# A change to a kernel

A Trainium2 kernel in raw Bass. Each change is traced through the code before it is run; then its result is given, and at the end why.

## The inputs

From the reference program:

~~~python
kernel_name = 'mk_adaln_ffn_d1_seqx_r2_033c92'
~~~

The reference program's inputs, by name, type and shape:

~~~text
x: float32 [32, 128, 2048]
condB_codebook: float32 [32]
L0_cond_weight: float32 [2048, 2048]
L0_cond_scale_log: float32 [2048, 16, 1]
L0_cond_lora_A: float32 [64, 2048]
L0_cond_lora_B: float32 [2048, 64]
L0_ffn_W_base: float32 [2048, 2048]
L0_ffn_b_base: float32 [2048]
L0_ffn_A_w: float32 [16, 2048]
L0_ffn_B_w: float32 [2048, 16]
L0_ffn_router_w: float32 [8, 2048]
L0_ffn_cores: float32 [8, 16, 16]
~~~

## The kernel

This version passes the check below.

~~~python
import numpy as np
from contextlib import ExitStack
import concourse.bass as bass
import concourse.mybir as mybir
F32 = mybir.dt.float32
F32R = mybir.dt.float32r
I32 = mybir.dt.int32
U8 = mybir.dt.uint8
ALU = mybir.AluOpType
ACT = mybir.ActivationFunctionType
AXX = mybir.AxisListType.X
D = 2048
H = D // 2
NB = 16
NQ = 2 * NB
NT = 32
NE = 8
NR = 16
XW = NE + NR
DX = D + XW
NC = 32
NJ = NC - 1
NP = 6
NV = NJ - NP
SPARE_AT = (0, 3, 9, 13, 17, 21)
CUT = (0, 384, 768, 1152, 1664, DX)
NCH = 5
GROW = float(2.0 ** 100)
FULL = 255.0
GROUP = (2, 3, 4, 4, 3)
NG = len(GROUP)
FIRST = tuple(sum(GROUP[:g]) for g in range(NG + 1))
GC_BEFORE = tuple(NCH * sum(n - 1 for n in GROUP[1:max(g, 1)]) for g in range(NG))
LAST = NG - 1
N0 = GROUP[0]
NMAX = max(GROUP)
LOOK0, LOOK = 1, 2
RAW = 2 * NMAX + 3
HIGH = 2 * NMAX
NM = 3
NS = NB * NCH
RING = 6
AHEAD = 3
ACT_CHUNKS, DVE_CHUNKS = (0, 2), (1, 3, 4)
PER_SLOT = tuple(len(range(p, NT, 3)) for p in range(3))
PER_RING = tuple(len(range(r, NS, RING)) for r in range(RING))
HOME = (2, 2, 0, 0, 1, 1)
RELEASED = (NS - 4, NS - 2, NS)
DIRECT = 4
QUAD = ((1, 4), (5, 4), (9, 4), (13, 3))
NDELTA = 16 * len(QUAD)
COMPUTE = (
    "es", "bk", "pd", "dl", "wg", "n", "neg", "mk", "mp", "ac", "tm", "pp", "cl", "ws", "we", "wh", "wl",
    "row", "g0", "hi", "lo", "used", "gc", "gh", "gl", "xh", "xl", "mc", "ea", "ed",
    "bw0", "bshi", "bs", "cr0", "s1", "s0", "m4", "mf", "m5", "e4", "ef", "e5",
    "mx", "nm", "ex", "sm", "rc", "pr", "z", "pz", "zt", "pm", "mh", "ml",
)
LOADS = (
    "sl", "lb", "cb", "id", "lf", "la0", "la1", "ds0", "ds1", "dq0", "dq1", *(f"w{r}" for r in range(RAW)), "r0", "r1", "r2",
    *(f"k{r}" for r in range(RING)), "x0", "x1", "x2", "pi0", "pi1", "pi2", "po0", "po1", "po2", "os0", "os1", "os2",
    "bw", "bb", "cr",
)
def group_of(b):
    return next(g for g in range(NG) if FIRST[g] <= b < FIRST[g + 1])
def units(q):
    for j in range(NV):
        yield ("unit", q, j)
        if j == 8 and q not in (2 * b for b in FIRST):
            yield ("split", q - 1)
    yield ("effect", q)
def startup():
    for q in range(2 * N0 + LOOK0):
        for j in range(NV):
            yield ("unit", q, j)
            if j == 7 and 0 < q <= 2 * N0:
                yield ("rows", q - 1)
            if j == 4 and 3 <= q <= 2 * N0 and q % 2:
                yield ("rows_out", (q - 3) // 2)
            if j == 12 and q == 2 * N0:
                yield ("x_first", 0)
        yield ("effect", q)
    yield ("rows_out", N0 - 1)
def weights_of(g, ahead):
    late = [ev for ev in ahead if ev[0] == "split"]
    ahead = [ev for ev in ahead if ev[0] != "split"]
    done = 0
    for s in range(NS):
        yield ("slot", g, s)
        if s % NB == NB - 1:
            yield ("chunk_out", g, s // NB)
        if s == NS - 10:
            yield ("x_first", g)
        goal = max(done, min(len(ahead), len(ahead) * (s + 1) // (NS - 6)))
        yield from ahead[done:goal]
        done = goal
    yield from late
def tokens_of(g, rest):
    done = 0
    for t in range(NT):
        for c in range(NCH):
            yield ("chunk", g, t, c)
            goal = max(done, min(len(rest), len(rest) * (NCH * t + c + 1) // (NT * NCH - 10)))
            yield from rest[done:goal]
            done = goal
    yield ("split", 2 * FIRST[g + 2] - 1)
    yield ("close", g)
def last_tokens():
    for t in range(-1, NT):
        yield ("step", t)
        if t + 1 < NT:
            yield ("route", t + 1)
        if t < 0:
            yield ("turn", 0)
            yield ("mix", 0)
            continue
        for c in range(NCH - 1):
            yield ("last", t, c)
            if c == 1 and t + 1 < NT:
                yield ("turn", t + 1)
            if c == 2 and t + 1 < NT:
                yield ("mix", t + 1)
        yield ("rest", t)
def walk():
    yield from startup()
    ready = 2 * N0 + LOOK0
    for g in range(NG):
        if g:
            ready = 2 * FIRST[g + 1] + (LOOK if g < LAST else 0)
            yield from weights_of(g, [ev for q in range(2 * FIRST[g + 1], ready) for ev in units(q)])
        if g < LAST:
            yield from tokens_of(g, [ev for q in range(ready, 2 * FIRST[g + 2]) for ev in units(q)])
    yield from last_tokens()
class Room:
    def __init__(self, nc, ctx):
        self.nc = nc
        self.top = -(-nc.sbuf_base // 32) * 32
        raw = [self.space(H * 4) for _ in range(RAW)]
        self.wr = [self.put(f"wr{r}", at, H) for r, at in enumerate(raw)]
        self.wl = [self.put(f"wl{r}", at, H, F32R) for r, at in enumerate(raw)]
        self.wh = [self.take(f"wh{r}", H, F32R) for r in range(HIGH)]
        self.gh = [self.take(f"gh{k}", DX, F32R) for k in range(NMAX)]
        at_gh, at_gl = self.top - DX * 4, self.top + (NMAX - 1) * DX * 4
        self.gl = [self.take(f"gl{k}", DX, F32R) for k in range(NMAX)]
        self.la = [self.put(f"la{k}", at_gh + 2048 * k, 512) for k in range(2)]
        self.lf = self.put("lf", at_gh + 4096, 128)
        self.ds = [self.put(f"ds{k}", at_gl + 4096 * k, H) for k in range(2)]
        at_x = [self.space(NMAX * 512) for _ in range(3)]
        self.xw = [self.put(f"xw{p}", at, NMAX * 128) for p, at in enumerate(at_x)]
        self.xl = [self.put(f"xl{p}", at, NMAX * 128, F32R) for p, at in enumerate(at_x)]
        self.xh = [self.take(f"xh{p}", NMAX * 128, F32R) for p in range(3)]
        at_p = [self.space(DX * 4) for _ in range(3)]
        self.part = [self.put(f"part{p}", at, DX) for p, at in enumerate(at_p)]
        self.rows = [self.put(f"rows{p}", at, DX) for p, at in enumerate(at_p)]
        at_k = [at_p[HOME[r]] + (r % 2) * 4096 for r in range(RING)]
        self.kw = [self.put(f"kw{r}", at, 512) for r, at in enumerate(at_k)]
        self.kl = [self.put(f"kl{r}", at, 512, F32R) for r, at in enumerate(at_k)]
        self.kh = [self.put(f"kh{r}", at + 2048, 512, F32R) for r, at in enumerate(at_k)]
        at_dl = self.top
        self.dl = [self.take(f"dl{k}", H) for k in range(2)]
        at_pp = self.top
        self.pp = self.take("pp", H)
        self.tm = self.take("tm", H)
        self.mk = [self.take(f"mk{k}", H, U8) for k in range(NM)]
        self.mp = [self.take(f"mp{k}", H, U8) for k in range(2)]
        at_lb = self.top
        self.lb = self.take("lb", H)
        self.sc = self.take("sc", NB * NB)
        self.rs = self.take("rs", NB * NB)
        self.idn = self.take("idn", 128)
        self.cb = self.take("cb", NC)
        self.cn = self.take("cn", NC)
        self.u = self.take("u", NC + 1)
        self.th = self.take("th", NJ)
        self.bj = self.take("bj", NJ)
        self.dj = self.take("dj", NJ)
        self.sm = self.take("sm", 2)
        assert self.top <= nc.sbuf_usable_end
        self.tmp = self.put("tmp", at_x[0], 1536)
        self.bw = self.put("bw", at_dl, D)
        self.bs = self.put("bs", at_pp, D, F32R, 96)
        self.sa = [self.put(f"sa{k}", at_lb + 512 * k, 128, F32R, 96) for k in range(3)]
        self.z = self.put("z", at_lb + 1536, 128)
        self.zt = self.put("zt", at_lb + 2048, 128)
        self.cr = self.put("cr", at_lb + 2560, 96)
        self.ex = self.put("ex", at_lb + 2944, NE)
        self.pe = self.put("pe", at_lb + 2976, NE)
        self.st = self.put("st", at_lb + 3008, 4)
        def bank(name, n=1):
            return ctx.enter_context(nc.psum_tensor(name, [128, n * 512], F32))[:]
        self.acc = bank("acc", 2)
        self.pd = bank("pd")
        self.m = [bank(f"m{c}") for c in range(NCH)]
        self.pz, self.pm, self.p5 = self.acc[:, 0:512], self.acc[:, 512:1024], self.pd
    def put(self, name, at, n, dtype=F32, rows=128):
        return self.nc.alloc_sbuf_tensor_at(name, [rows, n], dtype, offset=at)[:]
    def space(self, size):
        at = self.top
        self.top += -(-size // 32) * 32
        return at
    def take(self, name, n, dtype=F32):
        return self.put(name, self.space(n * (1 if dtype is U8 else 4)), n, dtype)
def grouped(t, a):
    return t.rearrange("p (a i) -> p a i", a=a)
def per_group(t, g0, n):
    return t[:, g0:g0 + n].unsqueeze(2).to_broadcast([128, n, 128])
def width(c):
    return CUT[c + 1] - CUT[c]
def cols(c):
    return slice(CUT[c], CUT[c + 1])
def k_landed(g, s):
    return 16 * ((g - 1) * PER_RING[s % RING] + s // RING + 1)
def slot_round(g, t):
    return 16 * (g * PER_SLOT[t % 3] + t // 3 + 1)
def wait_consumed(e, S, q):
    g = group_of(q // 2)
    if g == 0:
        e.wait_ge(S["row"], NB * (q // 2 + 1))
    else:
        e.wait_ge(S["used"], NS * g)
def wait_evacuated(e, S, g, t, c):
    if g == 0 and c in ACT_CHUNKS:
        e.wait_ge(S["ea"], len(ACT_CHUNKS) * t + ACT_CHUNKS.index(c) + 1)
    elif g == 0:
        e.wait_ge(S["ed"], len(DVE_CHUNKS) * t + DVE_CHUNKS.index(c) + 1)
    else:
        e.wait_ge(S["ed"], len(DVE_CHUNKS) * NT + NCH * NT * (g - 1) + NCH * t + c + 1)
def delta_places():
    places = {(0, 1): ("direct", 2), (0, 3): ("direct", 3)}
    places.update({(0, 5 + n): ("delta", n) for n in range(16)})
    late = [(q, j) for q in range(2 * N0 + 1, NQ) for j in (3, 9, 15, 21)]
    places.update({at: ("delta", 16 + n) for n, at in zip(range(NDELTA - 16), late)})
    return places
DELTA_AT = delta_places()
def raw_of(q):
    return q % RAW
def high_of(q):
    return q % HIGH
LOG2E, LN2H, LN2L = 1.4426950408889634, 0.693359375, -2.12194440054690581e-4
EXP = (1.0 / 40320, 1.0 / 5040, 1.0 / 720, 1.0 / 120, 1.0 / 24, 1.0 / 6, 0.5, 1.0, 1.0)
def scale_steps(e, R, S):
    s, kf, r, p2 = R.tmp[:, 0:256], R.tmp[:, 256:512], R.tmp[:, 512:768], R.tmp[:, 768:1024]
    k1, k2 = R.tmp[:, 1024:1280].bitcast(I32), R.tmp[:, 1280:1536].bitcast(I32)
    es = S["es"]
    e.wait_ge(S["sl"], 16)
    yield e.tensor_scalar(s, R.sc, 100.0, -110.0, ALU.min, ALU.max).then_inc(es, 1)
    e.wait_ge(es, 1)
    yield e.tensor_scalar(k2, s, LOG2E, None, ALU.mult).then_inc(es, 1)
    e.wait_ge(es, 2)
    yield e.tensor_copy(kf, k2).then_inc(es, 1)
    e.wait_ge(es, 3)
    yield e.scalar_tensor_tensor(r, kf, -LN2H, s, ALU.mult, ALU.add).then_inc(es, 1)
    e.wait_ge(es, 4)
    yield e.scalar_tensor_tensor(r, kf, -LN2L, r, ALU.mult, ALU.add).then_inc(es, 1)
    e.wait_ge(es, 5)
    yield e.tensor_scalar(p2, r, EXP[0], EXP[1], ALU.mult, ALU.add).then_inc(es, 1)
    e.wait_ge(es, 6)
    yield e.tensor_tensor(p2, p2, r, ALU.mult).then_inc(es, 1)
    for n, c in enumerate(EXP[2:-1]):
        e.wait_ge(es, 7 + n)
        yield e.scalar_tensor_tensor(p2, p2, c, r, ALU.add, ALU.mult).then_inc(es, 1)
    e.wait_ge(es, 13)
    yield e.tensor_scalar(p2, p2, EXP[-1], None, ALU.add).then_inc(es, 1)
    e.wait_ge(es, 14)
    yield e.tensor_scalar(k1, k2, 1, None, ALU.arith_shift_right).then_inc(es, 1)
    e.wait_ge(es, 15)
    yield e.tensor_tensor(k2, k2, k1, ALU.subtract).then_inc(es, 1)
    for n, k in enumerate((k1, k2)):
        e.wait_ge(es, 16 + 2 * n)
        yield e.tensor_scalar(k, k, 127.0, None, ALU.add).then_inc(es, 1)
        e.wait_ge(es, 17 + 2 * n)
        yield e.tensor_scalar(k, k, 23, None, ALU.logical_shift_left).then_inc(es, 1)
    e.wait_ge(es, 20)
    yield e.tensor_tensor(p2, p2, R.tmp[:, 1024:1280], ALU.mult).then_inc(es, 1)
    e.wait_ge(es, 21)
    yield e.tensor_tensor(R.sc, p2, R.tmp[:, 1280:1536], ALU.mult).then_inc(es, 1)
    e.wait_ge(es, 22)
    yield e.reciprocal(R.rs[:, 0:NB], R.sc[:, 0:NB]).then_inc(es, 1)
    yield e.reciprocal(R.rs[:, NB:], R.sc[:, NB:]).then_inc(es, 1)
SCALE_FIRST, SCALE_READY = 23, 24
def book_steps(e, R, S):
    cb, cn, th, dj, sm, u = R.cb, R.cn, R.th, R.dj, R.sm, R.u
    bk = S["bk"]
    e.wait_ge(S["cb"], 16)
    yield e.tensor_scalar(cn, cb, -1.0, None, ALU.mult).then_inc(bk, 1)
    e.wait_ge(bk, 1)
    yield e.tensor_tensor(cn, cn, cb, ALU.max).then_inc(bk, 1)
    e.wait_ge(bk, 2)
    yield e.tensor_reduce(sm[:, 0:1], cn, AXX, ALU.max).then_inc(bk, 1)
    e.wait_ge(bk, 3)
    yield e.tensor_scalar(sm[:, 0:1], sm[:, 0:1], 1e-8, None, ALU.max).then_inc(bk, 1)
    e.wait_ge(bk, 4)
    yield e.reciprocal(sm[:, 1:2], sm[:, 0:1]).then_inc(bk, 1)
    e.wait_ge(bk, 5)
    yield e.tensor_scalar(cn, cb, sm[:, 1:2], None, ALU.mult).then_inc(bk, 1)
    e.wait_ge(bk, 6)
    yield e.tensor_tensor(th, cn[:, 0:NJ], cn[:, 1:NC], ALU.add).then_inc(bk, 1)
    e.wait_ge(bk, 7)
    yield e.tensor_scalar(th, th, 0.5, None, ALU.mult).then_inc(bk, 1)
    yield e.tensor_tensor(dj, cn[:, 1:NC], cn[:, 0:NJ], ALU.subtract).then_inc(bk, 1)
    e.wait_ge(bk, 9)
    yield e.tensor_scalar(dj, dj, 1.0 / FULL, None, ALU.mult).then_inc(bk, 1)
    yield e.memset(u[:, 0:1], -3e38).then_inc(bk, 1)
    yield e.memset(u[:, NC:NC + 1], 3e38).then_inc(bk, 1)
    for n, g in enumerate((16, 8, 4, 2, 1)):
        m = NC // (2 * g)
        e0, e1 = g, g + 2 * g * (m - 1) + 1
        e.wait_ge(bk, 12 + 2 * n)
        yield e.tensor_tensor(u[:, e0:e1:2 * g], th[:, e0 - 1:e1 - 1:2 * g], u[:, e0 - g:e1 - g:2 * g],
                              ALU.max).then_inc(bk, 1)
        e.wait_ge(bk, 13 + 2 * n)
        yield e.tensor_tensor(u[:, e0:e1:2 * g], u[:, e0:e1:2 * g], u[:, e0 + g:e1 + g:2 * g],
                              ALU.min).then_inc(bk, 1)
    e.wait_ge(bk, 22)
    yield e.tensor_scalar(R.bj, u[:, 1:NC], -GROW, None, ALU.mult).then_inc(bk, 1)
BOOK_READY = 23
def sync_program(e, R, S, io, part, delta, out):
    def raw(q):
        b, h = q // 2, q % 2
        if q >= RAW:
            wait_consumed(e, S, q - RAW)
        e.dma_start(R.wr[raw_of(q)], io["w"][b][:, h * H:(h + 1) * H]).then_inc(S[f"w{raw_of(q)}"], 16)
    def lora(Q):
        first, n = QUAD[Q]
        if Q >= 2:
            e.wait_ge(S["pd"], DIRECT + 16 * (Q - 1))
        e.dma_start(R.la[Q % 2][:, 0:128 * n], io["la"][:, 128 * first:128 * (first + n)]).then_inc(S[f"la{Q % 2}"], 16)
    def delta_out(n):
        ot, p = n % 16, n // 2 % 2
        first, many = QUAD[n // 16]
        e.wait_ge(S["dl"], DIRECT + n + 1)
        e.dma_start(delta[first:first + many, :, (ot - 1) * 128:(ot + 1) * 128].rearrange("b p i -> p b i"),
                    R.ds[p][:, 0:256 * many].rearrange("p (b i) -> p b i", b=many)).then_inc(S[f"ds{p}"], 16)
    def delta_in(q):
        b, h = q // 2, q % 2
        pairs = 8 * ((b - 1) // 4) + 4 * h + 4
        for p in range(2):
            e.wait_ge(S[f"ds{p}"], 16 * (pairs // 2))
        e.wait_ge(S["we"], q - 1)
        e.dma_start(R.dl[q % 2], delta[b, :, h * H:(h + 1) * H]).then_inc(S[f"dq{q % 2}"], 16)
    def row(r):
        if r >= 3:
            e.wait_ge(S["row"], r - 2)
        e.dma_start(R.rows[r % 3], io["wb"][r % NB]).then_inc(S[f"r{r % 3}"], 16)
    def weight(g, s):
        r, c, t = s % RING, s // NB, s % NB
        if s >= RING:
            e.wait_ge(S["used"], NS * (g - 1) + s - RING + 1)
        else:
            p = HOME[r]
            e.wait_ge(S[f"po{p}"], 16 * g * PER_SLOT[p])
        e.dma_start(R.kw[r][:, 0:width(c)], io["wb"][t][:, cols(c)]).then_inc(S[f"k{r}"], 16)
    def load_x(g, t):
        if t >= 3 and g < LAST:
            e.wait_ge(S["mc"], NCH * (NT * g + t - 2))
        elif t >= 3:
            e.wait_ge(S["mf"], 4 * (t - 2))
        elif g:
            e.wait_ge(S["mc"], NCH * NT * g)
        a, n = FIRST[g] * 128, GROUP[g] * 128
        e.dma_start(R.xw[t % 3][:, 0:n], io["x"][t][:, a:a + n]).then_inc(S[f"x{t % 3}"], 16)
    def load_part(g, t):
        if t < 3:
            e.wait_ge(S["used"], NS * (g - 1) + RELEASED[t])
        elif g < LAST:
            e.wait_ge(S[f"po{t % 3}"], slot_round(g, t - 3))
        else:
            e.wait_ge(S[f"os{t % 3}"], 16 * (t // 3))
        e.dma_start(R.part[t % 3], part[t]).then_inc(S[f"pi{t % 3}"], 16)
    def store_part(g, t):
        for c in range(NCH):
            wait_evacuated(e, S, g, t, c)
        e.dma_start(part[t], R.part[t % 3]).then_inc(S[f"po{t % 3}"], 16)
    def store_out(t):
        e.wait_ge(S["ef"], 4 * t + 4)
        e.wait_ge(S["e5"], t + 1)
        e.dma_start(out[t], R.part[t % 3][:, 0:D]).then_inc(S[f"os{t % 3}"], 16)
    e.dma_start(R.sc, io["sl"]).then_inc(S["sl"], 16)
    e.dma_start(R.lb, io["lb"]).then_inc(S["lb"], 16)
    e.dma_start(R.lf, io["la"][:, 0:128]).then_inc(S["lf"], 16)
    e.dma_start(R.cb, io["cb"].partition_broadcast(128)).then_inc(S["cb"], 16)
    raw(0)
    raw(1)
    lora(0)
    e.dma_start(R.idn, io["id"]).then_inc(S["id"], 16)
    for q in range(2, 2 * N0 + 1):
        raw(q)
    for r in range(3):
        row(r)
    lora(1)
    for ev in walk():
        what, at = ev[0], ev[1:]
        if what == "unit":
            q, j = at
            if j == 0 and 2 * N0 < q + 1 < NQ:
                raw(q + 1)
            if at in DELTA_AT:
                kind, n = DELTA_AT[at]
                if kind == "delta" and n % 2:
                    delta_out(n)
                if kind == "delta" and n % 16 == 15 and n // 16 + 2 < len(QUAD):
                    lora(n // 16 + 2)
            if j == 5 and 1 <= q < NQ - 1:
                delta_in(q + 1)
            if at == (1, 12):
                e.wait_ge(S["es"], SCALE_READY)
                load_x(0, 0)
                load_x(0, 1)
        elif what == "rows":
            for r in range(8 * at[0] + 3, min(8 * at[0] + 11, NB * N0)):
                row(r)
        elif what == "slot":
            g, s = at
            if s + RING < NS:
                weight(g, s + RING)
            if s == NS - 20:
                load_x(g, 0)
                load_x(g, 1)
            if s == NS - 5:
                load_part(g, 0)
            if s == NS - 3:
                load_part(g, 1)
            if s == NS - 1:
                load_part(g, 2)
        elif what == "chunk":
            g, t, c = at
            if c == 0:
                if t + 2 < NT:
                    load_x(g, t + 2)
                if t:
                    store_part(g, t - 1)
            if c == 3 and g and t and t + 2 < NT:
                load_part(g, t + 2)
            if t == NT - 1 and c == 1:
                for s in range(4):
                    weight(g + 1, s)
        elif what == "close":
            store_part(at[0], NT - 1)
            weight(at[0] + 1, 4)
            weight(at[0] + 1, 5)
        elif what == "split" and at[0] == NQ - 1:
            e.wait_ge(S["bw0"], 1)
            for k in (0, 32, 64):
                e.dma_start(R.bw[k:k + NR, :], io["bw"]).then_inc(S["bw"], 16)
            for k in (0, 64):
                e.dma_start(R.bw[k + NR:k + NR + 1, :], io["b"]).then_inc(S["bb"], 16)
            e.wait_ge(S["cr0"], 1)
            for k in (0, 32, 64):
                e.dma_start(R.cr[:, k:k + NR], io["cores"]).then_inc(S["cr"], 16)
        elif what == "step":
            t = at[0]
            if 0 <= t < NT - 2:
                load_x(LAST, t + 2)
            if t >= 1:
                store_out(t - 1)
        elif what == "last" and at[1] == 2 and 1 <= at[0] < NT - 2:
            load_part(LAST, at[0] + 2)
    store_out(NT - 1)
    for p in range(3):
        e.wait_ge(S[f"os{p}"], 16 * PER_SLOT[p])
def tensor_program(e, R, S):
    def direct(h, r):
        if h == r == 0:
            e.wait_ge(S["lb"], 16)
            e.wait_ge(S["lf"], 16)
        else:
            e.wait_ge(S["dl"], 2 * h + r)
        for k in range(4):
            ot = (4 * r + k) * 128
            done = e.matmul(R.pd[:, k * 128:(k + 1) * 128], R.lb[64 * h:64 * h + 64, ot:ot + 128],
                            R.lf[64 * h:64 * h + 64, :], start=True, stop=True)
        done.then_inc(S["pd"], 1)
    def delta(n):
        Q, h, ot = n // 16, n % 16 // 8, n % 8 * 128
        if n % 16 == 0:
            e.wait_ge(S[f"la{Q % 2}"], 16 * (Q // 2 + 1))
        e.wait_ge(S["dl"], DIRECT + n)
        w = 128 * QUAD[Q][1]
        e.matmul(R.pd[:, 0:w], R.lb[64 * h:64 * h + 64, ot:ot + 128], R.la[Q % 2][64 * h:64 * h + 64, 0:w],
                 start=True, stop=True).then_inc(S["pd"], 1)
    def own(b, c):
        return CUT[c] <= b * 128 < CUT[c + 1]
    def one(bank, b, c):
        o = b * 128 - CUT[c]
        return e.matmul(bank[:, o:o + 128], R.idn, R.idn, start=False, stop=True)
    def rows(q):
        b, h = q // 2, q % 2
        e.wait_ge(S["we"], q + 1)
        for t in range(8 * h, 8 * h + 8):
            r = NB * b + t
            e.wait_ge(S[f"r{r % 3}"], 16 * (r // 3 + 1))
            for c in range(NCH):
                if t == 0 and b:
                    e.wait_ge(S["lo"], NCH * (b - 1) + c + 1)
                done = e.matmul(R.m[c][:, 0:width(c)], R.wr[raw_of(q)][:, (t % 8) * 128:(t % 8 + 1) * 128],
                                R.rows[r % 3][:, cols(c)], start=t == 0, stop=t == NB - 1 and not own(b, c))
            done.then_inc(S["row"], 1)
        if h:
            if b == 0:
                e.wait_ge(S["id"], 16)
            one(R.m[next(c for c in range(NCH) if own(b, c))], b,
                next(c for c in range(NCH) if own(b, c))).then_inc(S["g0"], 1)
    def slot(g, s):
        c, t, n = s // NB, s % NB, GROUP[g]
        if s == 0:
            e.wait_ge(S["wl"], 2 * FIRST[g + 1] - 2 * N0)
        e.wait_ge(S["gl"], NS * (g - 1) + s + 1)
        h, w = t // 8, width(c)
        for i in range(n):
            b, v = FIRST[g] + i, c * n + i
            q = 2 * b + h
            bank = R.m[v % NCH]
            if t == 0:
                if v < NCH:
                    wait_evacuated(e, S, g - 1, NT - 1, v)
                else:
                    e.wait_ge(S["lo"], NCH * FIRST[g] + v - NCH + 1)
            at = slice((t % 8) * 128, (t % 8 + 1) * 128)
            high, low = R.wh[high_of(q)][:, at], R.wl[raw_of(q)][:, at]
            kh, kl = R.kh[s % RING][:, 0:w], R.kl[s % RING][:, 0:w]
            e.matmul(bank[:, 0:w], high, kh, start=t == 0, stop=False)
            e.matmul(bank[:, 0:w], high, kl, start=False, stop=False)
            done = e.matmul(bank[:, 0:w], low, kh, start=False, stop=t == NB - 1 and not own(b, c))
            if t == NB - 1 and own(b, c):
                done = one(bank, b, c)
            if i == n - 1:
                done.then_inc(S["used"], 1)
            elif t == NB - 1:
                done.then_inc(S["gc"], 1)
    def product(g, t, c, stop):
        n, w = GROUP[g], width(c)
        for k in range(n):
            at = slice(k * 128, (k + 1) * 128)
            xh, xl = R.xh[t % 3][:, at], R.xl[t % 3][:, at]
            gh, gl = R.gh[k][:, cols(c)], R.gl[k][:, cols(c)]
            e.matmul(R.m[c][:, 0:w], xh, gh, start=k == 0, stop=False)
            e.matmul(R.m[c][:, 0:w], xh, gl, start=False, stop=False)
            done = e.matmul(R.m[c][:, 0:w], xl, gh, start=False, stop=stop and k == n - 1)
        return done
    def ready(g, t, c):
        if t == 0:
            n = GROUP[g]
            if g == 0:
                e.wait_ge(S["lo"], NCH * (n - 1) + c + 1)
            else:
                e.wait_ge(S["lo"], NCH * FIRST[g] + max(NCH * (n - 1) + c, c * n + n - 1) + 1)
    def chunk(g, t, c):
        if c == 0:
            e.wait_ge(S["xl"], NT * g + t + 1)
        ready(g, t, c)
        if t:
            wait_evacuated(e, S, g, t - 1, c)
        product(g, t, c, True).then_inc(S["mc"], 1)
    def route(t):
        e.wait_ge(S["xl"], NT * LAST + t + 1)
        ready(LAST, t, NCH - 1)
        if t:
            e.wait_ge(S["e4"], t)
        product(LAST, t, NCH - 1, True).then_inc(S["m4"], 1)
    def low(bank, t, c, start):
        c0, c1 = CUT[c], min(CUT[c + 1], D)
        return e.matmul(bank[:, 0:c1 - c0], R.sa[t % 3], R.bs[:, c0:c1], start=start, stop=True)
    def last(t, c):
        ready(LAST, t, c)
        if t:
            e.wait_ge(S["ef"], 4 * (t - 1) + c + 1)
        product(LAST, t, c, False)
        if c == 0:
            e.wait_ge(S["ml"], t + 1)
            if t == 0:
                e.wait_ge(S["bs"], 1)
        low(R.m[c], t, c, False).then_inc(S["mf"], 1)
    def rest(t):
        if t:
            e.wait_ge(S["e5"], t)
        else:
            e.wait_ge(S["dl"], DIRECT + NDELTA)
        low(R.p5, t, NCH - 1, True).then_inc(S["m5"], 1)
    def turn(t):
        e.wait_ge(S["z"], t + 1)
        if t:
            e.wait_ge(S["zt"], t)
        else:
            e.wait_ge(S["cl"], NQ)
        e.transpose(R.pz[:, 0:128], R.z, R.idn).then_inc(S["pz"], 1)
    def mix(t):
        e.wait_ge(S["zt"], t + 1)
        if t:
            e.wait_ge(S["ml"], t)
        else:
            e.wait_ge(S["cr"], 48)
        e.matmul(R.pm[0:96, 0:128], R.cr, R.zt, start=True, stop=True).then_inc(S["pm"], 1)
    direct(0, 0)
    direct(0, 1)
    for ev in walk():
        what, at = ev[0], ev[1:]
        if what == "unit":
            q, j = at
            if at in DELTA_AT:
                kind, n = DELTA_AT[at]
                if kind == "direct":
                    direct(n // 2, n % 2)
                else:
                    delta(n)
        elif what == "rows":
            rows(*at)
        elif what == "slot":
            slot(*at)
        elif what == "chunk":
            chunk(*at)
        elif what == "route":
            route(*at)
        elif what == "turn":
            turn(*at)
        elif what == "mix":
            mix(*at)
        elif what == "last":
            last(*at)
        elif what == "rest":
            rest(*at)
def scalar_program(e, R, S):
    def direct(h, r):
        e.wait_ge(S["pd"], 2 * h + r + 1)
        e.activation(R.dl[h][:, r * 512:(r + 1) * 512], R.pd, ACT.Copy, scale=0.5).then_inc(S["dl"], 1)
    def delta(n):
        p, ot, many = n // 2 % 2, n % 2 * 128, QUAD[n // 16][1]
        e.wait_ge(S["pd"], DIRECT + n + 1)
        if n >= 4 and n % 2 == 0:
            e.wait_ge(S[f"ds{p}"], 16 * (n // 4))
        e.activation(R.ds[p][:, 0:256 * many].rearrange("p (b i) -> p b i", b=many)[:, :, ot:ot + 128],
                     R.pd[:, 0:128 * many].rearrange("p (b i) -> p b i", b=many), ACT.Copy,
                     scale=0.5).then_inc(S["dl"], 1)
    def unit(q, j):
        k, w = NV * q + j, R.wr[raw_of(q)]
        if j == 0:
            e.wait_ge(S["n"], q + 1)
            if q == 0:
                e.wait_ge(S["bk"], BOOK_READY)
        if k >= NM:
            e.wait_ge(S["ac"], k - NM + 1)
        e.activation(R.mk[k % NM], w, ACT.Identity, bias=R.bj[:, j:j + 1], scale=GROW).then_inc(S["mk"], 1)
        if j == 1:
            if q:
                e.wait_ge(S["cl"], q)
            e.activation(R.acc, w, ACT.Copy, scale=-1.0).then_inc(S["neg"], 1)
        if j in SPARE_AT:
            i = SPARE_AT.index(j)
            k = NP * q + i
            if k >= 2:
                e.wait_ge(S["tm"], k - 1)
            e.activation(R.mp[k % 2], w, ACT.Identity, bias=R.bj[:, NV + i:NV + i + 1], scale=GROW).then_inc(S["mp"], 1)
    def split(q):
        e.wait_ge(S["we"], q + 1)
        if q - HIGH >= 2 * N0:
            wait_consumed(e, S, q - HIGH)
        e.activation(R.wh[high_of(q)], R.wr[raw_of(q)], ACT.Copy).then_inc(S["wh"], 1)
    def weight(g, s):
        r, w = s % RING, width(s // NB)
        e.wait_ge(S[f"k{r}"], k_landed(g, s))
        e.activation(R.kh[r][:, 0:w], R.kw[r][:, 0:w], ACT.Copy).then_inc(S["gh"], 1)
    def rows_out(b):
        e.wait_ge(S["g0"], b + 1)
        for c in range(NCH):
            e.activation(R.gh[b][:, cols(c)], R.m[c][:, 0:width(c)], ACT.Copy).then_inc(S["hi"], 1)
    def chunk_out(g, c):
        n = GROUP[g]
        for i in range(n):
            v = c * n + i
            if i < n - 1:
                e.wait_ge(S["gc"], GC_BEFORE[g] + c * (n - 1) + i + 1)
            else:
                e.wait_ge(S["used"], NS * (g - 1) + NB * (c + 1))
            e.activation(R.gh[i][:, cols(c)], R.m[v % NCH][:, 0:width(c)], ACT.Copy).then_inc(S["hi"], 1)
    def split_x(g, t):
        n = GROUP[g] * 128
        e.wait_ge(S[f"x{t % 3}"], slot_round(g, t))
        e.activation(R.xh[t % 3][:, 0:n], R.xw[t % 3][:, 0:n], ACT.Copy).then_inc(S["xh"], 1)
    def evacuate(t, c):
        if t >= 3 and c == ACT_CHUNKS[0]:
            e.wait_ge(S[f"po{t % 3}"], slot_round(0, t - 3))
        e.wait_ge(S["mc"], NCH * t + c + 1)
        e.activation(R.part[t % 3][:, cols(c)], R.m[c][:, 0:width(c)], ACT.Copy).then_inc(S["ea"], 1)
    def low_weights():
        e.wait_ge(S["bw"], 48)
        e.wait_ge(S["bb"], 32)
        e.wait_ge(S["cl"], NQ)
        e.wait_ge(S["pp"], NP * NQ)
        e.activation(R.bs, R.bw[0:96, :], ACT.Copy).then_inc(S["bshi"], 1)
    def exps(t):
        e.wait_ge(S["nm"], t + 1)
        e.activation(R.ex, R.part[t % 3][:, D + NR:DX], ACT.Exp, bias=R.st[:, 1:2], scale=1.0).then_inc(S["ex"], 1)
    def turn(t):
        e.wait_ge(S["pz"], t + 1)
        if t:
            e.wait_ge(S["pm"], t)
        e.activation(R.zt, R.pz[:, 0:128], ACT.Copy).then_inc(S["zt"], 1)
    def mix(t):
        e.wait_ge(S["pm"], t + 1)
        if t == 0:
            e.wait_ge(S["s0"], 3)
        if t >= 3:
            e.wait_ge(S["m5"], t - 2)
        for k in (0, 32, 64):
            e.activation(R.sa[t % 3][k:k + NR, :], R.pm[k:k + NR, 0:128], ACT.Copy).then_inc(S["mh"], 1)
    direct(0, 0)
    direct(0, 1)
    for ev in walk():
        what, at = ev[0], ev[1:]
        if what == "unit":
            q, j = at
            unit(q, j)
            if at in DELTA_AT:
                kind, n = DELTA_AT[at]
                if kind == "direct":
                    direct(n // 2, n % 2)
                else:
                    delta(n)
        elif what == "rows_out":
            rows_out(*at)
        elif what == "split":
            split(*at)
        elif what == "slot":
            g, s = at
            if s + AHEAD < NS:
                weight(g, s + AHEAD)
            if g == LAST and s == 20:
                low_weights()
        elif what == "chunk_out":
            chunk_out(*at)
        elif what == "x_first":
            split_x(at[0], 0)
            if at[0] == LAST:
                split_x(LAST, 1)
        elif what == "chunk":
            g, t, c = at
            if c == 0 and t + 1 < NT:
                split_x(g, t + 1)
            if g == 0 and (c - 1) in ACT_CHUNKS:
                evacuate(t, c - 1)
            if t == NT - 1 and c == 3:
                weight(g + 1, 0)
                weight(g + 1, 1)
        elif what == "close":
            weight(at[0] + 1, 2)
        elif what == "route":
            exps(*at)
        elif what == "turn":
            turn(*at)
        elif what == "mix":
            mix(*at)
        elif what == "last":
            t, c = at
            if c == 2 and t + 2 < NT:
                split_x(LAST, t + 2)
def vector_program(e, R, S):
    scales, book = scale_steps(e, R, S), book_steps(e, R, S)
    for _ in range(max(SCALE_READY, BOOK_READY)):
        next(scales, None)
        next(book, None)
    def unit(q, j):
        k = NV * q + j
        e.wait_ge(S["mk"], k + 1)
        if j == 0:
            e.wait_ge(S["neg"], q + 1)
        else:
            e.wait_ge(S["ac"], k)
        e.scalar_tensor_tensor(R.acc, R.mk[k % NM], R.dj[:, j:j + 1], R.acc, ALU.mult, ALU.add).then_inc(S["ac"], 1)
        if j == NV - 1:
            e.wait_ge(S["ac"], k + 1)
            e.wait_ge(S["pp"], NP * (q + 1))
            e.scalar_tensor_tensor(R.wr[raw_of(q)], R.acc, R.cn[:, 0:1], R.pp, ALU.add, ALU.add).then_inc(S["cl"], 1)
    def low_part(k, c, bank, count):
        e.wait_ge(S["hi"], count)
        e.tensor_tensor(R.gl[k][:, cols(c)], bank[:, 0:width(c)], R.gh[k][:, cols(c)].bitcast(F32),
                        ALU.subtract).then_inc(S["lo"], 1)
    def evacuate(g, t, c):
        p = R.part[t % 3][:, cols(c)]
        if g == 0 and c in DVE_CHUNKS:
            if t >= 3 and c == DVE_CHUNKS[0]:
                e.wait_ge(S[f"po{t % 3}"], slot_round(0, t - 3))
            e.wait_ge(S["mc"], NCH * t + c + 1)
            e.tensor_copy(p, R.m[c][:, 0:width(c)]).then_inc(S["ed"], 1)
        elif g:
            if c == 0:
                e.wait_ge(S[f"pi{t % 3}"], slot_round(g - 1, t))
            e.wait_ge(S["mc"], NCH * (NT * g + t) + c + 1)
            e.tensor_tensor(p, R.m[c][:, 0:width(c)], p, ALU.add).then_inc(S["ed"], 1)
    def weight(g, s):
        r, w = s % RING, width(s // NB)
        e.wait_ge(S["gh"], NS * (g - 1) + s + 1)
        e.tensor_tensor(R.kl[r][:, 0:w], R.kw[r][:, 0:w], R.kh[r][:, 0:w].bitcast(F32),
                        ALU.subtract).then_inc(S["gl"], 1)
    def route(t):
        p, st = R.part[t % 3], R.st
        e.wait_ge(S[f"pi{t % 3}"], slot_round(LAST - 1, t))
        e.wait_ge(S["m4"], t + 1)
        e.tensor_tensor(p[:, cols(NCH - 1)], R.m[NCH - 1][:, 0:width(NCH - 1)], p[:, cols(NCH - 1)],
                        ALU.add).then_inc(S["e4"], 1)
        e.wait_ge(S["e4"], t + 1)
        e.tensor_reduce(st[:, 0:1], p[:, D + NR:DX], AXX, ALU.max).then_inc(S["mx"], 1)
        e.wait_ge(S["mx"], t + 1)
        e.tensor_scalar(st[:, 1:2], st[:, 0:1], -1.0, None, ALU.mult).then_inc(S["nm"], 1)
        e.wait_ge(S["ex"], t + 1)
        e.tensor_reduce(st[:, 2:3], R.ex, AXX, ALU.add).then_inc(S["sm"], 1)
        e.wait_ge(S["sm"], t + 1)
        e.reciprocal(st[:, 3:4], st[:, 2:3]).then_inc(S["rc"], 1)
        e.wait_ge(S["rc"], t + 1)
        e.tensor_scalar(R.pe, R.ex, st[:, 3:4], 2.0, ALU.mult, ALU.mult).then_inc(S["pr"], 1)
        e.wait_ge(S["pr"], t + 1)
        if t:
            e.wait_ge(S["pz"], t)
        e.tensor_tensor(R.z.rearrange("p (a r) -> p a r", a=NE), R.pe.unsqueeze(2).to_broadcast([128, NE, NR]),
                        p[:, D:D + NR].unsqueeze(1).to_broadcast([128, NE, NR]), ALU.mult).then_inc(S["z"], 1)
    def mix(t):
        sa = R.sa[t % 3][32:32 + NR, :]
        e.wait_ge(S["mh"], 3 * t + 3)
        e.tensor_tensor(sa, R.pm[32:32 + NR, 0:128], sa.bitcast(F32), ALU.subtract).then_inc(S["ml"], 1)
    def finish(t, c):
        p = R.part[t % 3][:, cols(c)]
        e.wait_ge(S["mf"], 4 * t + c + 1)
        e.tensor_tensor(p, R.m[c][:, 0:width(c)], p, ALU.add).then_inc(S["ef"], 1)
    def rest(t):
        p = R.part[t % 3][:, CUT[NCH - 1]:D]
        e.wait_ge(S["m5"], t + 1)
        e.tensor_tensor(p, R.p5[:, 0:D - CUT[NCH - 1]], p, ALU.add).then_inc(S["e5"], 1)
    for ev in walk():
        what, at = ev[0], ev[1:]
        if what == "unit":
            unit(*at)
        elif what == "rows_out":
            for c in range(NCH):
                low_part(at[0], c, R.m[c], NCH * at[0] + c + 1)
        elif what == "chunk_out":
            g, c = at
            n = GROUP[g]
            for i in range(n):
                low_part(i, c, R.m[(c * n + i) % NCH], NCH * FIRST[g] + c * n + i + 1)
        elif what == "chunk":
            g, t, c = at
            if c:
                evacuate(g, t, c - 1)
            elif t:
                evacuate(g, t - 1, NCH - 1)
            if t == NT - 1 and c == 3:
                weight(g + 1, 0)
                weight(g + 1, 1)
        elif what == "close":
            evacuate(at[0], NT - 1, NCH - 1)
            weight(at[0] + 1, 2)
        elif what == "split" and at[0] == NQ - 1:
            e.wait_ge(S["we"], NQ)
            e.memset(R.bw, 0.0).then_inc(S["bw0"], 1)
            e.wait_ge(S["pd"], DIRECT + NDELTA)
            e.memset(R.cr, 0.0).then_inc(S["cr0"], 1)
        elif what == "slot":
            g, s = at
            if s + AHEAD < NS:
                weight(g, s + AHEAD)
            if at == (LAST, 20):
                e.wait_ge(S["bshi"], 1)
                e.tensor_tensor(R.bs[64:96, :], R.bw[64:96, :], R.bs[64:96, :].bitcast(F32),
                                ALU.subtract).then_inc(S["bs"], 1)
        elif what == "route":
            route(*at)
        elif what == "mix":
            mix(*at)
        elif what == "last":
            t, c = at
            if c:
                finish(t, c - 1)
        elif what == "rest":
            finish(at[0], NCH - 2)
            rest(*at)
def gpsimd_program(e, R, S):
    def normalise(q):
        w, d = R.wr[raw_of(q)], R.dl[q % 2]
        e.wait_ge(S[f"w{raw_of(q)}"], 16 * (q // RAW + 1))
        for r in range(2):
            part = slice(512 * r, 512 * r + 512)
            if q < 2:
                e.wait_ge(S["dl"], 2 * q + r + 1)
            elif r == 0:
                e.wait_ge(S[f"dq{q % 2}"], 16 * (q // 2))
            e.tensor_tensor(w[:, part], w[:, part], d[:, part], ALU.add).then_inc(S["wg"], 1)
        e.wait_ge(S["wg"], 2 * q + 2)
        e.wait_ge(S["es"], SCALE_FIRST if q < 2 else SCALE_READY)
        e.tensor_tensor(grouped(w, 8), grouped(w, 8), per_group(R.rs, 8 * q, 8), ALU.mult).then_inc(S["n"], 1)
    def spare(q, i):
        k = NP * q + i
        w = R.wr[raw_of(q)]
        e.wait_ge(S["mp"], k + 1)
        if k == 0:
            e.wait_ge(S["bk"], BOOK_READY)
            e.wait_ge(S["n"], 1)
        else:
            e.wait_ge(S["pp"], k)
        e.tensor_scalar(R.tm, R.mp[k % 2], R.dj[:, NV + i:NV + i + 1], 0.0, ALU.mult, ALU.add).then_inc(S["tm"], 1)
        if i == 0 and q:
            e.wait_ge(S["cl"], q)
        e.wait_ge(S["tm"], k + 1)
        e.tensor_tensor(R.pp, R.pp if i else w, R.tm, ALU.add).then_inc(S["pp"], 1)
    def effective(q):
        w = R.wr[raw_of(q)]
        e.wait_ge(S["cl"], q + 1)
        e.tensor_tensor(grouped(w, 8), grouped(w, 8), per_group(R.sc, 8 * q, 8), ALU.mult).then_inc(S["ws"], 1)
        e.wait_ge(S["ws"], q + 1)
        e.tensor_tensor(w, w, R.dl[q % 2], ALU.add).then_inc(S["we"], 1)
    def split(q):
        e.wait_ge(S["wh"], q - 2 * N0 + 1)
        e.tensor_tensor(R.wl[raw_of(q)], R.wr[raw_of(q)], R.wh[high_of(q)].bitcast(F32),
                        ALU.subtract).then_inc(S["wl"], 1)
    def split_x(g, t):
        n = GROUP[g] * 128
        e.wait_ge(S["xh"], NT * g + t + 1)
        e.tensor_tensor(R.xl[t % 3][:, 0:n], R.xw[t % 3][:, 0:n], R.xh[t % 3][:, 0:n].bitcast(F32),
                        ALU.subtract).then_inc(S["xl"], 1)
    def clear():
        e.wait_ge(S["pd"], DIRECT + NDELTA)
        for k in range(3):
            e.memset(R.sa[k].bitcast(F32), 1.0).then_inc(S["s1"], 1)
        e.wait_ge(S["s1"], 3)
        for k in range(3):
            e.memset(R.sa[k][32:64, :].bitcast(F32), 0.0).then_inc(S["s0"], 1)
            e.wait_ge(S["s0"], k + 1)
    normalise(0)
    for ev in walk():
        what, at = ev[0], ev[1:]
        if what == "unit":
            q, j = at
            if j in SPARE_AT:
                spare(q, SPARE_AT.index(j))
            if j == 9 and q + 1 < NQ:
                normalise(q + 1)
        elif what == "effect":
            effective(*at)
        elif what == "split":
            split(*at)
        elif what == "slot":
            if at == (LAST, 20):
                clear()
        elif what == "x_first":
            split_x(at[0], 0)
            if at[0] == LAST:
                split_x(LAST, 1)
        elif what == "chunk":
            g, t, c = at
            if c == 0 and t + 1 < NT:
                split_x(g, t + 1)
        elif what == "last":
            t, c = at
            if c == 2 and t + 2 < NT:
                split_x(LAST, t + 2)
def build(nc, io, out):
    part = nc.dram_tensor("part", [NT, 128, DX], F32, kind="Internal").ap()
    delta = nc.dram_tensor("delta", [NB, 128, D], F32, kind="Internal").ap()
    with ExitStack() as ctx:
        R = Room(nc, ctx)
        S = {name: ctx.enter_context(nc.semaphore(f"s_{name}")) for name in COMPUTE}
        S.update({name: ctx.enter_context(nc.semaphore(f"d_{name}")) for name in LOADS})
        with nc.Block() as block:
            @block.sync
            def _(e):
                sync_program(e, R, S, io, part, delta, out)
            @block.scalar
            def _(e):
                scalar_program(e, R, S)
            @block.vector
            def _(e):
                vector_program(e, R, S)
            @block.gpsimd
            def _(e):
                gpsimd_program(e, R, S)
            @block.tensor
            def _(e):
                tensor_program(e, R, S)
def kernel(x, condB_codebook, L0_cond_weight, L0_cond_scale_log, L0_cond_lora_A, L0_cond_lora_B, L0_ffn_W_base,
           L0_ffn_b_base, L0_ffn_A_w, L0_ffn_B_w, L0_ffn_router_w, L0_ffn_cores):
    import concourse.bacc as bacc
    from concourse.bass_utils import run_bass_kernel_spmd
    def lay(a):
        return np.ascontiguousarray(a)
    x = np.asarray(x)
    wide = np.concatenate([np.asarray(L0_ffn_W_base), np.asarray(L0_ffn_A_w), np.asarray(L0_ffn_router_w)], axis=0)
    la = np.asarray(L0_cond_lora_A)
    arrays = {
        "x": lay(x.reshape(NT, 128, NB, 128).transpose(0, 3, 2, 1).reshape(NT, 128, D)),
        "w": lay(np.asarray(L0_cond_weight).reshape(NB, 128, NB, 128).transpose(2, 1, 0, 3).reshape(NB, 128, D)),
        "sl": lay(np.asarray(L0_cond_scale_log).reshape(NB, 128, NB).transpose(1, 2, 0).reshape(128, NB * NB)),
        "lb": lay(np.asarray(L0_cond_lora_B).reshape(2, 1024, 64).transpose(0, 2, 1).reshape(128, 1024)),
        "la": lay(np.concatenate([la, la], axis=0)),
        "wb": lay(wide.T.reshape(NB, 128, DX)),
        "cores": lay(np.asarray(L0_ffn_cores).reshape(128, NR)),
        "bw": lay(np.asarray(L0_ffn_B_w).T),
        "b": lay(np.asarray(L0_ffn_b_base).reshape(1, D)),
        "cb": lay(np.asarray(condB_codebook)),
        "id": np.eye(128, dtype=np.float32),
    }
    nc = bacc.Bacc("TRN2", target_bir_lowering=False, num_devices=1)
    io = {k: nc.dram_tensor(f"in_{k}", a.shape, F32, kind="ExternalInput").ap() for k, a in arrays.items()}
    out = nc.dram_tensor("out", [NT, 128, D], F32, kind="ExternalOutput").ap()
    build(nc, io, out)
    r = run_bass_kernel_spmd(nc, [{f"in_{k}": a for k, a in arrays.items()}], core_ids=[0])
    return r.results[0]["out"].reshape(32, 128, D)
~~~

## The check

Each version is built for the chip and then run in the instruction-level simulator with its race detector on. The run must end, and the outputs must be finite and agree with the reference within bounds. A version can fail by a data race, a semaphore race, a deadlock, NaN or inf, wrong values, a read of memory that it has not written, or a refusal by the build. The simulator fills memory that was never written with NaN and refuses most reads of bytes that still belong to an earlier tile. The race detector takes semaphore waits and drains, with what follows from them, as order. Queue order serves between TensorE's matmuls and transposes, except in the row-tile case below; on another engine it does not order a compute instruction's write after an earlier compute instruction's read, whatever the distance. It also counts as data races, when nothing orders them, two engines on one PSUM bank and 32-partition quadrant, reads included; two matmuls from different row tiles of one tiling mode into one bank and quadrant; and two Pool instructions in which different Q7 cores both read or both write the same 16 partitions, the cores being counted from each operand's start partition. A wait on an engine's compute instruction covers its earlier compute instructions. Most reads of SBUF or PSUM bytes last written under another tensor's name are refused, padding included.

## Change 1, to the kernel above

~~~diff
--- before.py
+++ after.py
@@ -27,7 +27,7 @@
 NCH = 5
 GROW = float(2.0 ** 100)
 FULL = 255.0
-GROUP = (2, 3, 4, 4, 3)
+GROUP = (4, 4, 4, 4)
 NG = len(GROUP)
 FIRST = tuple(sum(GROUP[:g]) for g in range(NG + 1))
 GC_BEFORE = tuple(NCH * sum(n - 1 for n in GROUP[1:max(g, 1)]) for g in range(NG))
@@ -41,7 +41,7 @@
 NS = NB * NCH
 RING = 6
 AHEAD = 3
-ACT_CHUNKS, DVE_CHUNKS = (0, 2), (1, 3, 4)
+ACT_CHUNKS, DVE_CHUNKS = (0, 2, 3), (1, 4)
 PER_SLOT = tuple(len(range(p, NT, 3)) for p in range(3))
 PER_RING = tuple(len(range(r, NS, RING)) for r in range(RING))
 HOME = (2, 2, 0, 0, 1, 1)
@@ -50,7 +50,7 @@
 QUAD = ((1, 4), (5, 4), (9, 4), (13, 3))
 NDELTA = 16 * len(QUAD)
 COMPUTE = (
-    "es", "bk", "pd", "dl", "wg", "n", "neg", "mk", "mp", "ac", "tm", "pp", "cl", "ws", "we", "wh", "wl",
+    "es", "bk", "pd", "dl", "wg", "n", "neg", "mk", "ac", "tm", "pp", "cl", "ws", "we", "wh", "wl",
     "row", "g0", "hi", "lo", "used", "gc", "gh", "gl", "xh", "xl", "mc", "ea", "ed",
     "bw0", "bshi", "bs", "cr0", "s1", "s0", "m4", "mf", "m5", "e4", "ef", "e5",
     "mx", "nm", "ex", "sm", "rc", "pr", "z", "pz", "zt", "pm", "mh", "ml",
@@ -161,7 +161,6 @@
         self.pp = self.take("pp", H)
         self.tm = self.take("tm", H)
         self.mk = [self.take(f"mk{k}", H, U8) for k in range(NM)]
-        self.mp = [self.take(f"mp{k}", H, U8) for k in range(2)]
         at_lb = self.top
         self.lb = self.take("lb", H)
         self.sc = self.take("sc", NB * NB)
@@ -173,6 +172,7 @@
         self.th = self.take("th", NJ)
         self.bj = self.take("bj", NJ)
         self.dj = self.take("dj", NJ)
+        self.df = self.take("df", NP)
         self.sm = self.take("sm", 2)
         assert self.top <= nc.sbuf_usable_end
         self.tmp = self.put("tmp", at_x[0], 1536)
@@ -227,7 +227,7 @@
 def delta_places():
     places = {(0, 1): ("direct", 2), (0, 3): ("direct", 3)}
     places.update({(0, 5 + n): ("delta", n) for n in range(16)})
-    late = [(q, j) for q in range(2 * N0 + 1, NQ) for j in (3, 9, 15, 21)]
+    late = [(q, j) for q in range(1, NQ) for j in ((3, 5) if q <= 2 * N0 else (3, 9, 15, 21))]
     places.update({at: ("delta", 16 + n) for n, at in zip(range(NDELTA - 16), late)})
     return places
 DELTA_AT = delta_places()
@@ -298,21 +298,23 @@
     yield e.tensor_scalar(th, th, 0.5, None, ALU.mult).then_inc(bk, 1)
     yield e.tensor_tensor(dj, cn[:, 1:NC], cn[:, 0:NJ], ALU.subtract).then_inc(bk, 1)
     e.wait_ge(bk, 9)
+    yield e.tensor_copy(R.df, dj[:, NV:NJ]).then_inc(bk, 1)
+    e.wait_ge(bk, 10)
     yield e.tensor_scalar(dj, dj, 1.0 / FULL, None, ALU.mult).then_inc(bk, 1)
     yield e.memset(u[:, 0:1], -3e38).then_inc(bk, 1)
     yield e.memset(u[:, NC:NC + 1], 3e38).then_inc(bk, 1)
     for n, g in enumerate((16, 8, 4, 2, 1)):
         m = NC // (2 * g)
         e0, e1 = g, g + 2 * g * (m - 1) + 1
-        e.wait_ge(bk, 12 + 2 * n)
+        e.wait_ge(bk, 13 + 2 * n)
         yield e.tensor_tensor(u[:, e0:e1:2 * g], th[:, e0 - 1:e1 - 1:2 * g], u[:, e0 - g:e1 - g:2 * g],
                               ALU.max).then_inc(bk, 1)
-        e.wait_ge(bk, 13 + 2 * n)
+        e.wait_ge(bk, 14 + 2 * n)
         yield e.tensor_tensor(u[:, e0:e1:2 * g], u[:, e0:e1:2 * g], u[:, e0 + g:e1 + g:2 * g],
                               ALU.min).then_inc(bk, 1)
-    e.wait_ge(bk, 22)
+    e.wait_ge(bk, 23)
     yield e.tensor_scalar(R.bj, u[:, 1:NC], -GROW, None, ALU.mult).then_inc(bk, 1)
-BOOK_READY = 23
+BOOK_READY = 24
 def sync_program(e, R, S, io, part, delta, out):
     def raw(q):
         b, h = q // 2, q % 2
@@ -642,12 +644,6 @@
             if q:
                 e.wait_ge(S["cl"], q)
             e.activation(R.acc, w, ACT.Copy, scale=-1.0).then_inc(S["neg"], 1)
-        if j in SPARE_AT:
-            i = SPARE_AT.index(j)
-            k = NP * q + i
-            if k >= 2:
-                e.wait_ge(S["tm"], k - 1)
-            e.activation(R.mp[k % 2], w, ACT.Identity, bias=R.bj[:, NV + i:NV + i + 1], scale=GROW).then_inc(S["mp"], 1)
     def split(q):
         e.wait_ge(S["we"], q + 1)
         if q - HIGH >= 2 * N0:
@@ -887,13 +883,14 @@
     def spare(q, i):
         k = NP * q + i
         w = R.wr[raw_of(q)]
-        e.wait_ge(S["mp"], k + 1)
+        if i == 0:
+            e.wait_ge(S["n"], q + 1)
         if k == 0:
             e.wait_ge(S["bk"], BOOK_READY)
-            e.wait_ge(S["n"], 1)
         else:
             e.wait_ge(S["pp"], k)
-        e.tensor_scalar(R.tm, R.mp[k % 2], R.dj[:, NV + i:NV + i + 1], 0.0, ALU.mult, ALU.add).then_inc(S["tm"], 1)
+        e.tensor_scalar(R.tm, w, R.u[:, 1 + NV + i:2 + NV + i], R.df[:, i:i + 1], ALU.is_gt,
+                        ALU.mult).then_inc(S["tm"], 1)
         if i == 0 and q:
             e.wait_ge(S["cl"], q)
         e.wait_ge(S["tm"], k + 1)
~~~

### Trace

1. The hunks, in order.
 - `GROUP = (4, 4, 4, 4)`: NG=4, FIRST=(0,4,8,12,16), N0 goes 2→4, LAST=3. NMAX=4, RAW=11 and HIGH=8 stay.
 - `ACT_CHUNKS, DVE_CHUNKS = (0, 2, 3), (1, 4)`: chunk 3 of group 0 moves to ScalarE; touches `ea`, `ed`, bank m3 and `part`.
 - Semaphore `mp` and buffers `mp0`, `mp1` go.
 - `df`, 6 fp32 columns, is added after `dj`.
 - `delta_places`: late deltas start at q=1, two per q up to q=8, then four.
 - `book_steps`: one copy into `df`; `bk` thresholds shift by one; BOOK_READY=24.
 - `unit` on ScalarE loses the `mp` activations.
 - `spare` on GpSimd reads `w`, `u` and `df` directly with is_gt and mult.

2. Book counts. Increments: cn 1, 2; sm 3, 4, 5; cn 6; th 7, 8; dj 9; df 10; dj scaled 11; memsets 12, 13. The five rounds wait 13, 14, then 15, 16, up to 21, 22, and leave 23; `e.wait_ge(bk, 23)` precedes `bj`, which gives 24. The driver loop calls `next` max(24, 24) times, so all 24 steps are emitted. The scaling waits `bk` 10, so the copy has read `dj` first. Closed.

3. Does the new spare compute the same term? The mask was GROW*(w-u) into uint8, with bias from `bj[:, NV+i]` = -GROW*u[1+NV+i]. The new scalar is `R.u[:, 1 + NV + i:2 + NV + i]`; for i=5 it is column 31, inside NC+1=33 columns. `df` holds the unscaled dj[:, 25:31], six columns. Both scalars are fp32 [128,1] in SBUF, legal for GpSimd. Values match.

4. Order of the new read of `w`. `if i == 0: e.wait_ge(S["n"], q + 1)` covers normalise. VectorE's overwrite at j=24 waits `e.wait_ge(S["pp"], NP * (q + 1))`, reached only after all six spares. `tm` is rewritten after `pp` ≥ k. The removed waits on `tm` guarded only `mp`. Closed.

5. Chunk 3 on ScalarE. `(c - 1) in ACT_CHUNKS` fires at c=1, 3 and 4. `wait_evacuated` for t, c=3 asks `ea` ≥ 3t+3, its third increment of that t. VectorE gives `ed` 2 per t; group 1 starts at 2*32=64, matching `len(DVE_CHUNKS) * NT`. The `po` guard sits on c=0 for ScalarE and c=1 for VectorE, each its first chunk. Closed.

6. Startup with N0=4. Units q=0..8 are emitted. `rows(q-1)` comes at j=7 of q=1..8; `rows_out` 0, 1, 2 at (3,4), (5,4), (7,4); `rows_out(3)` after q=8. PE's rows(2) waits `lo` ≥ 5, which rows_out(0) at (3,4) gives before (3,7). rows(6) waits `lo` 11..15, from rows_out(2) at (7,4). The raw loads q=0..10 need no consumption wait, as RAW=11. No cycle appears here.

7. Delta schedule by hand. Deltas 0..15 are at (0,5)..(0,20). Late pairs: q=1..8 with j=3 and 5 give n=16..31. Then q=9 gives 32..35, q=12 ends at 47, q=16 ends at 63. `delta_in(11)` at (10,5) needs 16 pairs, hence n=31, placed at (8,5). `delta_in(18)` at (17,5) needs pairs up to 20, hence n=39, placed at q=10. The supply is early enough.

8. Where do the delta buffers live? `at_gh, at_gl = self.top - DX * 4, self.top + (NMAX - 1) * DX * 4`. DX*4 = 8288 bytes, a multiple of 32. After four `gh`, `at_gh` is the start of gh3, and `at_gl` the start of gl3. So la0 is gh3 bytes 0..2047, la1 2048..4095, lf 4096..4607; ds0 and ds1 are gl3 bytes 0..8191. Is gh3 now written while the delta work is alive? With N0=2, startup wrote only gh0 and gh1, and group 1 (three blocks) only gh0..gh2. With N0=4, `rows_out(3)` runs `e.activation(R.gh[b][:, cols(c)], ...)` with b=3, at the end of startup.

9. State of la at that point. Sync's `lora(n // 16 + 2)` issues lora(2) at n=15, event (0,20), into la0 after `pd` ≥ 20. It issues lora(3) at n=31, event (8,5), into la1 after `pd` ≥ 36. The consumers are `delta(32)` at (9,3), waiting `la0` ≥ 32, and `delta(48)` at (13,3), waiting `la1` ≥ 32. Both stand after startup.

10. Is the ScalarE write to gh3 ordered against those DMA writes? Before it, ScalarE waits `g0` ≥ 4, set by PE after rows(7) at (8,7). PE's last la waits before that are `la0` ≥ 16 (n=0) and `la1` ≥ 16 (n=16). No engine has waited `la0` ≥ 32 or `la1` ≥ 32. The Trainium skill's DMA page says DMAs through one queue or engine are not ordered and only the full completion semaphore orders them. The c=0 write of gh3, columns 0..383, bytes 0..1535, overlaps the lora(2) DMA write of la0 bytes 0..2047. Columns 384..1151 also cross la1 and the lora(3) write. This race exists on every schedule, if nothing else orders the two.

11. The gl3 side. `delta_out(31)` at (8,5) reads ds1. The first wait demanding its completion is `delta_in(11)` at (10,5), or ScalarE's `ds1` ≥ 128 at n=34. VectorE's `low_part(3, c, ...)` writes gl3 after `hi` only, and ScalarE had not waited for that DMA. A second unordered pair follows, DMA read against VectorE write.

12. Had timing been benign, what would follow? `delta(32)` would read la0 bytes last written as gh3, which the simulator refuses. ScalarE's `delta(32)` would also write ds0 over gl3 while group 0 products read it. The layout conflict has a memory-ownership consequence and wrong data too, but both come after the gh3 write.

13. Remaining places. The SBUF top falls by 2048 bytes for `mp` and grows 32 for `df`. `bs` needs 8192 bytes at `at_pp`, exactly pp plus tm. `tokens_of(g)` uses FIRST[g+2] for g ≤ 2, so at most FIRST[4]=16. The last group has n=4; x buffers hold NMAX*128 columns. No earlier fault arises.

14. Weighing. The book, spare and evacuation edits close. The larger first group brings gh3 and gl3 into use during startup, while la0, la1 and ds still serve deltas 32..63. The first thing met is likely the ScalarE write of gh3 against the lora(2) DMA write. The read of another tensor's bytes at delta(32) ranks second, wrong values third. The forecast is a data race.

Verdict before the run: it fails with a data race (chance of passing: 3 in 100).

### Result

The version read memory that it had not written, or went out of bounds.

~~~text
RuntimeError: Attempt to read data for sbuf tensor la0_87 (id: 44) accessed memory that's potentially conflicting with
  - gh3_82 (line 195, 
~~~

## Trying a fix

Steps 8 and 12 found this: the refused `la0_87` (id 44) is the low-rank input, and `gh3_82` is the tensor laid over it. The message is cut after `gh3_82`'s "line 195,". The `ds` pair on `gl3` has the same slip; the repair moves both into unused `wh` space.

~~~diff
--- before.py
+++ after.py
@@ -140,9 +140,9 @@
         self.wh = [self.take(f"wh{r}", H, F32R) for r in range(HIGH)]
         self.gh = [self.take(f"gh{k}", DX, F32R) for k in range(NMAX)]
-        at_gh, at_gl = self.top - DX * 4, self.top + (NMAX - 1) * DX * 4
+        at_low = self.top - NMAX * DX * 4 - 4 * H * 4
         self.gl = [self.take(f"gl{k}", DX, F32R) for k in range(NMAX)]
-        self.la = [self.put(f"la{k}", at_gh + 2048 * k, 512) for k in range(2)]
-        self.lf = self.put("lf", at_gh + 4096, 128)
-        self.ds = [self.put(f"ds{k}", at_gl + 4096 * k, H) for k in range(2)]
+        self.lf = self.put("lf", at_low, 128)
+        self.la = [self.put(f"la{k}", at_low + 4096 + 2048 * k, 512) for k in range(2)]
+        self.ds = [self.put(f"ds{k}", at_low + 8192 + 4096 * k, H) for k in range(2)]
         at_x = [self.space(NMAX * 512) for _ in range(3)]
         self.xw = [self.put(f"xw{p}", at, NMAX * 128) for p, at in enumerate(at_x)]
@@ -228,5 +228,5 @@
     places = {(0, 1): ("direct", 2), (0, 3): ("direct", 3)}
     places.update({(0, 5 + n): ("delta", n) for n in range(16)})
-    late = [(q, j) for q in range(1, NQ) for j in ((3, 5) if q <= 2 * N0 else (3, 9, 15, 21))]
+    late = [(q, j) for q in range(1, NQ) for j in (3, 9, 15, 21)]
     places.update({at: ("delta", 16 + n) for n, at in zip(range(NDELTA - 16), late)})
     return places
@@ -647,4 +647,7 @@
     def split(q):
         e.wait_ge(S["we"], q + 1)
+        if q == 2 * N0 + HIGH - 2:
+            for p in range(2):
+                e.wait_ge(S[f"ds{p}"], 4 * NDELTA)
         if q - HIGH >= 2 * N0:
             wait_consumed(e, S, q - HIGH)
~~~

Deltas now end at (12, 21). `lf`, `la` and `ds` lie in wh4, wh5 and wh6 with wh7, first written by splits 12 to 15, from (13, 8) on. ScalarE's `pd` waits cover the matmul reads; the new `ds` waits for 256 cover all 16 stores per buffer. No SBUF is added. The denser startup deltas follow walk order, so no cycle appears. An untested fault of the larger groups or the new spare could still show. Chance of passing: 83 in 100.

The patched version passed the check.

The pass confirms the move of `lf`, `la` and `ds` together with the earlier delta places; neither hunk was run alone, and the patched version was not run on a chip. It cures the fault and keeps the groups of four. It gives up the spread of two deltas per q in startup. The added `ds` waits at `split(14)` may repeat order that later loads already give, and no run tested them alone.

## Why change 1 failed

The deciding rule is the check's: most reads of bytes last written under another tensor's name are refused, and this matmul read is one. `chunk(0, 0, 0)` and `chunk(0, 0, 1)` wait for `lo` 16 and 17, so gh3's columns 0 to 767 are written before `delta(32)` at (9,3).

In the starting kernel, group 2 was the first of four blocks, and delta 63 at (16,21) came before it. A chip would be harmed, by the code's own order: `delta(32)` would multiply by gh3 data, and ds0 would overwrite gl3.

The trace in hindsight. Step 14 ranked wrongly, on the strength of step 10: "This race exists on every schedule." Steps 8, 9 and 12 had the real cause, and step 12 even named the refused read, but placed it after a race that the message does not show.

Step 11 assumed that only a wait on that DMA's own semaphore orders its read. Within one ring, a later packet's write comes after an earlier packet's read. `delta_in(9)` is issued after `delta_out(31)` at (8,5). GpSimd waits for it in `normalise(9)`, and VectorE's `pp` wait of 54 at (8,24) follows, before gl3 is written. Where both DMAs use the same rings, that orders the pair.

The starting kernel has the same form: `delta_out(63)` reads ds1 in gl3, and the first wait for `ds1` 256 is in `delta_in(27)` at (26,5). Group 2 writes gl3 earlier, and that version passes.

Step 10's pair is a write after a DMA write, and it is ordered: in `rows(7)` PE waits for row loads that Sync issued after lora(3), each SDMA engine's increment lands after its earlier writes, and `g0` carries that to ScalarE. The printed message names gh3 as the last writer of la0's bytes, so both writes had run by then and no race was reported.

To carry over. When a group size or schedule constant grows, list the buffers overlaid on the newly used index and compare their last use with its first write. If both an ownership conflict and a missing DMA wait follow, test the missing wait against similar pairs in the passing kernel before ranking it first.
